# A change to a kernel

A Trainium2 kernel in raw Bass. Each change is traced through the code before it is run; then its result is given, and at the end why.

## The inputs

The reference program's inputs, by name, type and shape:

~~~text
L0_attn_hidden_states: float32 [8, 512, 128]
L0_attn_Wq: float32 [128, 128]
L0_attn_bq: float32 [128]
L0_attn_Wk: float32 [128, 128]
L0_attn_bk: float32 [128]
L0_attn_Wv: float32 [128, 128]
L0_attn_bv: float32 [128]
L0_attn_Wo: float32 [384, 128]
L0_attn_bo: float32 [128]
L0_attn_Wg: float32 [128, 3]
L0_attn_bg: float32 [3]
L0_attn_Wc: float32 [512, 128]
L0_attn_bc: float32 [128]
L0_attn_Ws: float32 [128, 1]
L0_attn_bs: float32 [1]
L0_ffn_Wq: float32 [1024, 128]
L0_ffn_keys: float32 [8, 32, 2, 64]
L0_ffn_W_down: float32 [8192, 128]
L0_ffn_W_up: float32 [8192, 128]
~~~

## The kernel

This version passes the check below. Parts that the changes do not touch are left out, as marked.

~~~python
from contextlib import ExitStack
import concourse.bass as bass
from concourse import mybir
from concourse.alu_op_type import AluOpType as ALU
F32 = mybir.dt.float32
BF16 = mybir.dt.bfloat16
ACT = mybir.ActivationFunctionType
AX_X = mybir.AxisListType.X
P = 128
RATIO = 4
SELECT_K = 64
WINDOW = 32
# ... lines 13 to 15 left out
HEADS = 8
# ... lines 17 to 19 left out
VECS = 2 * HEADS
SLOTS = 22
PAIRS = [(5, 0), (6, 0), (7, 0), (0, 7), (0, 6), (0, 5), (0, 4), (0, 3), (0, 2), (0, 1), (2, 0),
# ... lines 23 to 26 left out
CANDS = len(PAIRS)
THIRDS = CANDS - 1 - 2 * SLOTS
TWO = 2 * CANDS
# ... lines 30 to 32 left out
for slot in range(SLOTS):
    held = PAIRS[slot:CANDS - 1:SLOTS]
# ... lines 35 to 54 left out
HALF_H = HEADS // 2
def program(nc, x, wq, bq, wk, bk, wv, bv, wo, bo, wg, bg, wc, bc, ws, bs,
            ffn_wq, ffn_keys, ffn_down, ffn_up, out):
    B, L, D = x.shape
    assert D == P and L % P == 0 and B % 2 == 0
    TB = L // P
    TILES = B * TB
# ... lines 62 to 66 left out
    LAST = 2
    SCALE = float((D // N_HEADS) ** -0.5)
    HK = HEADS * KEYS
    assert TB == 4 and BLOCKS == P and TB * WKEYS + CS <= 512 and 2 * HK <= 512
    ctx = ExitStack()
    with ctx:
# ... lines 73 to 105 left out
        fwq_sb = sb("fwq_sb", [P, HEADS, D])
        keys_sb = sb("keys_sb", [P, 2, P])
        keysT = sb("keysT", [P, HEADS, 2, KEYS])
# ... lines 109 to 114 left out
        rank_sum = sb("rank_sum", [P, HALF_H, CANDS])
        rank_first = sb("rank_first", [P, HALF_H])
        gaps_of = sb("gaps_of", [P, HALF_H, CANDS])
# ... lines 118 to 176 left out
        gap = [sb(f"gap{i}", [P, HEADS, CANDS]) for i in range(4)]
        slot_gap = sb("slot_gap", [P, HEADS, SLOTS])
        last8 = [sb(f"last8_{i}", [P, HEADS, 8]) for i in range(2)]
        past = sb("past", [P, HEADS, CANDS])
        side = sb("side", [P, HEADS, CANDS], BF16)
        sideT = sb("sideT", [P, L], BF16)
        squareT = sb("squareT", [P, L], BF16)
        out_by = sb("out_by", [P, HEADS, CANDS])
        drop = sb("drop", [P, HEADS, CANDS])
        den = [sb(f"den{i}", [P, HEADS]) for i in range(2)]
        rden = [sb(f"rden{i}", [P, HEADS]) for i in range(2)]
        prob = [sb(f"prob{i}", [P, HEADS, CANDS]) for i in range(2)]
        wgt = [sb(f"wgt{i}", [P, HEADS, CANDS]) for i in range(2)]
        wgt4 = sb("wgt4", [P, HEADS // 2, CANDS])
        wgt2 = [sb(f"wgt2_{i}", [P, 2, CANDS]) for i in range(2)]
        last_drop = sb("last_drop", [P, HEADS, CANDS])
        last_y = sb("last_y", [P, TB, D])
# ... lines 194 to 197 left out
        tanh_f = sb("tanh_f", [P, TB, D])
        tanh1_f = sb("tanh1_f", [P, TB, D])
        half_f = sb("half_f", [P, TB, D])
        y1 = sb("y1", [P, TB, D])
        y3 = sb("y3", [P, TB, D])
# ... lines 203 to 227 left out
        out_by_done, drop_done, prob_done, sum_done, rden_done = (
            sem(n) for n in ("out_by_done", "drop_done", "prob_done", "sum_done", "rden_done"))
        half_out = sem("half_out")
        wgt_done, wgt4_done, wgt2_done, c_ready, c_out = (
            sem(n) for n in ("wgt_done", "wgt4_done", "wgt2_done", "c_ready", "c_out"))
        last_past, last_square, last_kept, last_wgt = (
            sem(n) for n in ("last_past", "last_square", "last_kept", "last_wgt"))
        late_act, last_act, last_norm, last_step, last_done = (
            sem(n) for n in ("late_act", "last_act", "last_norm", "last_step", "last_done"))
        last_moments = [sem("last_moments0"), sem("last_moments1")]
        act_done, f_ready, tanh_done, f_out = sem("act_done"), sem("f_ready"), sem("tanh_done"), sem("f_out")
# ... lines 239 to 248 left out
        y_step, y_free, y_done, y_stored = sem("y_step"), sem("y_free"), sem("y_done"), sem("y_stored")
# ... lines 250 to 272 left out
        def _(sp):
# ... lines 274 to 280 left out
            for k, src in enumerate([bs[0:1], bg[0:1], bg[1:2], bg[2:3]]):
                sp.dma_start(bz_sb[k * B:(k + 1) * B, :],
                             src.rearrange("(a n) -> a n", a=1).to_broadcast([B, 1])).then_inc(zw_in, 16)
# ... lines 284 to 300 left out
            def store_y(b):
                sp.wait_ge(y_done, b + 1)
# ... lines 303 to 309 left out
            for k in range(TB // LAST):
                sp.wait_ge(last_done, k + 1)
                sp.dma_start(out_v[:, bass.ds(TILES - TB + LAST * k, LAST), :], last_y[:, bass.ts(k, LAST), :]
                             ).then_inc(y_stored, 16)
            sp.wait_ge(y_stored, 16 * (B - 1 + TB // LAST))
        @block.gpsimd
        def _(pool):
# ... lines 317 to 344 left out
            def place_constants():
# ... lines 346 to 350 left out
                nc.gpsimd.memset(unit_col[:, TWO:TWO + 1], (CANDS / 2 - TOPK) / (OWN - CANDS / 2))
                nc.gpsimd.tensor_copy(unit_col[:, 0:TWO], ident[:, 0:TWO])
                nc.gpsimd.tensor_scalar(part_neg[:, :, :], part_id[:, :, 0:TWO], -1.0, None, ALU.mult)
                nc.gpsimd.tensor_scalar(own_block[:, :], ident[:, 0:TWO], OWN, None, ALU.mult)
                place(2, nc.gpsimd.memset(neg_block[:, :], -0.5))
                nc.gpsimd.affine_select(out=neg_block[:, 0:CANDS], in_=neg_block[:, 0:CANDS], compare_op=ALU.is_ge,
                                        fill=0.0, base=CANDS - 1, pattern=[[0, CANDS]], channel_multiplier=-1)
                place(3, nc.gpsimd.affine_select(out=neg_block[:, CANDS:TWO], in_=neg_block[:, CANDS:TWO],
                                                 compare_op=ALU.is_ge, fill=0.0, base=-CANDS, pattern=[[0, CANDS]],
                                                 channel_multiplier=1))
                place(PLACES, nc.gpsimd.tensor_tensor(own_block[:, :], own_block[:, :], neg_block[:, :], ALU.add))
            for g, (b0, b1) in enumerate(NORM_GROUPS):
# ... lines 363 to 368 left out
                nc.gpsimd.tensor_tensor(prod1[:, t], mv1[:, t, 0], rstd1[:, t], ALU.mult).then_inc(pool_step, 1)
                pool.wait_ge(pool_step, 3 * g + 3)
                nc.gpsimd.tensor_scalar(nmr1[:, t], prod1[:, t], -1.0, None, ALU.mult).then_inc(norm1_ready, 1)
                pool.wait_ge(norm1_ready, g + 1)
                for b in range(b0, b1):
                    if b in POOL_NORMS:
                        for t in range(TB * b, TB * b + TB):
                            last = nc.gpsimd.tensor_scalar(xn_all[:, t, :], x_sb[:, t, :], rstd1[:, t:t + 1],
                                                           nmr1[:, t:t + 1], ALU.mult, ALU.add)
# ... lines 378 to 380 left out
            def order_constants():
                nc.gpsimd.memset(ones16[:, :], 1.0)
                nc.gpsimd.tensor_scalar(half_diag[:, :], ident[:, :], 0.5, None, ALU.mult)
# ... lines 384 to 389 left out
            def past_of(n):
# ... lines 391 to 393 left out
                nc.gpsimd.tensor_tensor(past[:, :, :], gap[n % 4][:, :, :],
                                        last8[n % 2][:, :, 7:8].to_broadcast([P, HEADS, CANDS]),
                                        ALU.subtract).then_inc(past_done, 1)
            def count_matrix():
                pool.wait_ge(ahead_done, 1)
                nc.gpsimd.tensor_tensor(count_q32[0:TWO, :], ahead[0:TWO, :], neg_block[0:TWO, :], ALU.mult)
                nc.gpsimd.tensor_tensor(count_q[0:TWO, :], ahead[0:TWO, :], neg_block[0:TWO, :],
                                        ALU.mult).then_inc(count_q_done, 1)
            def square_of(n):
# ... lines 403 to 405 left out
                nc.gpsimd.tensor_tensor(squareT[0:TWO, :], sideT[0:TWO, :], sideT[0:TWO, :], ALU.mult).then_inc(square_done, 1)
            def drop_of(n):
                pool.wait_ge(out_by_done, n + 1)
                if n >= 1:
                    pool.wait_ge(prob_done, n)
                nc.gpsimd.tensor_tensor(drop[:, :, :], gap[n % 4][:, :, :], out_by[:, :, :],
                                        ALU.add).then_inc(drop_done, 1)
            def weigh(n):
                pool.wait_ge(rden_done, n + 1)
                w = wgt[n % 2]
                nc.gpsimd.tensor_tensor(w[:, :, :], prob[n % 2][:, :, :],
                                        rden[n % 2][:, :].unsqueeze(2).to_broadcast([P, HEADS, CANDS]),
                                        ALU.mult).then_inc(wgt_done, 1)
            def add_halves(n):
                pool.wait_ge(wgt_done, n + 1)
                w = wgt[n % 2]
                nc.gpsimd.tensor_tensor(wgt4[:, :, :], w[:, 0:HEADS // 2, :], w[:, HEADS // 2:HEADS, :],
# ... lines 423 to 429 left out
            def gelu_times_weights(b):
                pool.wait_ge(c_out, b + 1)
                if b >= 1:
                    pool.wait_ge(f_ready, b)
                nc.gpsimd.tensor_tensor(actT[:, :], geluT[:, bass.ts(b, L)], c_sb[:, :],
                                        ALU.mult).then_inc(act_done, 1)
# ... lines 436 to 446 left out
            def normalise_gates():
                pool.wait_ge(gate_inv, 1)
                nc.gpsimd.tensor_tensor(gates[:, :, :, :].rearrange("p g t b -> p g (t b)"), gsig[:, :, :],
                                        gnorm[:, :].unsqueeze(1).to_broadcast([P, 3, TILES]),
                                        ALU.mult).then_inc(gate_step, 1)
                pool.wait_ge(gate_step, 5)
            def scale_probs(b):
                pool.wait_ge(rinv_done, b + 1)
                nc.gpsimd.tensor_tensor(rgate[:, 0:TB], rinv[:, 0:TB],
                                        gates[:, WIN, :, bass.ds(b, 1)].rearrange("p t a -> p (t a)"), ALU.mult)
                nc.gpsimd.tensor_tensor(rgate[:, TB:TB + 2], rinv[:, TB:TB + 2],
                                        gates[:, COMP:SEL + 1, 0, bass.ds(b, 1)].rearrange("p g a -> p (g a)"),
                                        ALU.mult).then_inc(rgate_done, 1)
                pool.wait_ge(rgate_done, b + 1)
                nc.gpsimd.tensor_tensor(p_win[:, :, :], p_win[:, :, :],
                                        rgate[:, 0:TB].unsqueeze(2).to_broadcast([P, TB, WKEYS]), ALU.mult)
                nc.gpsimd.tensor_tensor(p_cs[:, 0:BLOCKS], p_cs[:, 0:BLOCKS],
                                        rgate[:, TB:TB + 1].to_broadcast([P, BLOCKS]), ALU.mult)
                nc.gpsimd.tensor_tensor(p_cs[0:SELECT_K, BLOCKS:CS], p_cs[0:SELECT_K, BLOCKS:CS],
                                        rgate[0:SELECT_K, TB + 1:TB + 2].to_broadcast([SELECT_K, SELECT_K]),
                                        ALU.mult).then_inc(p_scaled, 1)
            def norm2(b):
                pool.wait_ge(squares2, b + 1)
                nc.gpsimd.tensor_scalar(var2[:, :], sq2[:, :], 1.0 / D, 4e-6, ALU.mult, ALU.add).then_inc(norm2_step, 1)
                pool.wait_ge(norm2_step, b + 1)
                nc.gpsimd.tensor_tensor(rstd2[:, :], var2[:, :], neg_half[:, 0:TB], ALU.pow).then_inc(norm2_ready, 1)
            def gate_silu(b):
                pool.wait_ge(f_out, b + 1)
                if b >= 1:
                    pool.wait_ge(y_step, 2 * b)
                nc.gpsimd.tensor_tensor(y1[:, :, :], tanh1_f[:, :, :], half_f[:, :, :], ALU.mult).then_inc(y_step, 1)
            def gate_attention(b):
                pool.wait_ge(y_step, 2 * b + 1)
                pool.wait_ge(s_done, b + 1)
                if b >= 1:
                    pool.wait_ge(y_done, b)
                nc.gpsimd.tensor_tensor(y3[:, :, :], y1[:, :, :], s_norm[b % 2][:, :, :],
                                        ALU.mult).then_inc(y_step, 1)
            def add_input(b):
                pool.wait_ge(y_step, 2 * b + 2)
                pool.wait_ge(y_free, b + 1)
                nc.gpsimd.tensor_tensor(y_sb[:, :, :], y3[:, :, :], x_sb[:, bass.ts(b, TB), :],
                                        ALU.add).then_inc(y_done, 1)
            def turn(n):
# ... lines 491 to 513 left out
                    drop_of(n - 3)
                    add_halves(n - 4)
                    add_quarters(n - 4)
                    square_of(n - 2)
                    norm2(b - 1)
                else:
                    past_of(n - 2)
                    if b >= 2:
                        gate_attention(b - 2)
                    weigh(n - 4)
                    drop_of(n - 3)
                    add_halves(n - 4)
                    square_of(n - 2)
                    add_quarters(n - 4)
                    if b >= 2:
                        add_input(b - 2)
            count_matrix()
            order_constants()
            past_of(0)
            past_of(1)
            square_of(0)
            add_one()
            drop_of(0)
            square_of(1)
            sum_gates()
            normalise_gates()
            for n in range(TB, TILES):
                turn(n)
            past_of(TILES - 2)
            drop_of(TILES - 3)
            weigh(TILES - 4)
            square_of(TILES - 2)
            scale_probs(B - 1)
            add_halves(TILES - 4)
            add_quarters(TILES - 4)
            drop_of(TILES - 2)
            weigh(TILES - 3)
            add_halves(TILES - 3)
            add_quarters(TILES - 3)
            gate_silu(B - 2)
            gate_attention(B - 2)
            def last_variances(k):
                t = slice(LAST * k, LAST * k + LAST)
                pool.wait_ge(last_moments[k], 2)
                nc.gpsimd.tensor_scalar(var2[:, t], mv2[:, t, 1], 1.0, 4e-6, ALU.mult, ALU.add).then_inc(last_moments[k], 1)
                pool.wait_ge(last_moments[k], 3)
                nc.gpsimd.tensor_tensor(rstd2[:, t], var2[:, t], neg_half[:, t], ALU.pow).then_inc(last_moments[k], 1)
            add_input(B - 2)
            pool.wait_ge(s_done, B - 1)
            last_variances(0)
            last_variances(1)
        @block.scalar
        def _(act):
            act.dma_start(keys_sb[:, :, :], ffn_keys.rearrange("(t h) k s c -> (h k) t (s c)", t=2)).then_inc(keys_in, 16)
            for half in range(2):
                act.dma_start(fwq_sb[half * DKEY:(half + 1) * DKEY, :, :],
                              ffn_wq[bass.ts(half, HEADS * DKEY), :].rearrange("(h c) d -> c h d", h=HEADS)
                              ).then_inc(fwq_in, 16)
            def norm_rows(b):
                act.wait_ge(norm1_ready, 1 + [b0 <= b < b1 for b0, b1 in NORM_GROUPS].index(True))
                for t in range(TB * b, TB * b + TB):
                    last = nc.scalar.activation(xn_all[:, t, :], x_sb[:, t, :], ACT.Identity,
                                                bias=nmr1[:, t:t + 1], scale=rstd1[:, t:t + 1])
                last.then_inc(xn_done[b % 2], 1)
            act.wait_ge(consts, CONSTS)
            for at, length, i, j, di, dj in pair_runs(HALF_V):
                chosen = bass.AP(ident, (i * TOPK + j) % P, [[P, P], [0, 2], [di * TOPK + dj, length]])
                last = nc.scalar.activation(
                    expert_of[:, i // HALF_V, :].rearrange("p (k c) -> p k c", k=2)[:, :, at:at + length],
                    chosen, ACT.Copy)
            last.then_inc(expert_of_done, 1)
            def side_of(n):
                if n < TILES - 1:
                    act.wait_ge(past_done, n + 1)
                else:
                    act.wait_ge(last_past, 1)
                if n >= 1:
                    act.wait_ge(sideT_ready, n)
                nc.scalar.activation(side[:, :, :], past[:, :, :], ACT.Sign).then_inc(side_done, 1)
            def out_by_of(n):
                act.wait_ge(count_ready, n + 1)
                if n >= 1:
                    act.wait_ge(drop_done, n)
                nc.scalar.activation(out_by[:, :, :].rearrange("p h c -> p (h c)"), f_bank[:, 0:HEADS * CANDS], ACT.Relu,
                                     scale=OUT_SCALE).then_inc(out_by_done, 1)
            def take_sides(n):
                act.wait_ge(sideT_ready, n + 1)
                if n >= 1:
                    act.wait_ge(count_ready, n)
                src = f_bank if n < TILES - 1 else t_bank
                nc.scalar.activation(sideT[0:TWO, :], src[0:TWO, :], ACT.Copy).then_inc(sideT_out, 1)
            def take_topT(n):
                act.wait_ge(topT_ready, n + 1)
                nc.scalar.activation(topT[:, :], t_bank[:, 0:2 * P], ACT.Copy).then_inc(topT_out, 1)
            def take_gaps(n):
                act.wait_ge(gap_ready, n + 1)
                if n >= 4:
                    act.wait_ge(drop_done, n - 3)
                nc.scalar.activation(gap[n % 4][:, :, :].rearrange("p h c -> p (h c)"), t_bank[:, 0:HEADS * CANDS],
                                     ACT.Copy).then_inc(gap_out, 1)
# ... lines 614 to 628 left out
            for b in range(B):
                act.wait_ge(xt_full, b + 1)
                nc.scalar.activation(xT_all[:, bass.ts(b, L)], scratch[b % 2][:, :], ACT.Copy).then_inc(xt_out, 1)
                if b == 0:
                    act.wait_ge(consts, 3)
                    act.wait_ge(zw_in, 16 * ZW_DMAS)
                    for r in range(B):
                        last = nc.scalar.activation(zw_rows[:, r, :, r], zw_sb[:, :], ACT.Copy)
                    last.then_inc(zw_done, 1)
                if b == 3:
                    act.wait_ge(w_late, 16 * LATE_DMAS)
                    centre_outputs()
                if b == 4:
                    act.wait_ge(experts_ready, 1)
                    nc.scalar.activation(downT[:, :], c_bank[:, 0:TWO], ACT.Copy)
                    nc.scalar.activation(up_sb[:, :], c_bank[0:TWO, 2 * P:3 * P], ACT.Copy).then_inc(experts_in, 1)
                    nc.scalar.activation(ahead[0:TWO, :], c_bank[0:TWO, P:P + TWO], ACT.Sign,
                                         bias=half_col[0:TWO, 0:1]).then_inc(ahead_done, 1)
                    take_topT(0)
                if b + 2 in ACT_NORMS:
                    norm_rows(b + 2)
                if b == 5:
                    take_gaps(0)
            act.wait_ge(z_ready, 1)
            nc.scalar.activation(z_sb[:, :], z_bank[0:4 * B, :], ACT.Identity, bias=bz_sb[:, 0:1]).then_inc(z_done, 1)
            take_topT(1)
            side_of(0)
            take_gaps(1)
            act.wait_ge(count_full, 1)
            nc.scalar.activation(count_s[0:TWO + 1, :], c_bank[0:TWO + 1, P:P + TWO], ACT.Copy).then_inc(count_in, 1)
            for b in range(B):
                act.wait_ge(side_full, b + 1)
                nc.scalar.activation(geluT[:, bass.ts(b, L)], side_bank[b % 2][0:TWO, :],
                                     ACT.Gelu).then_inc(side_out, 1)
            act.wait_ge(w_late, 16 * LATE_DMAS)
            nc.scalar.activation(bqs_sb[:, :], bq_sb[:, :], ACT.Copy, scale=SCALE).then_inc(bqs_done, 1)
            act.wait_ge(bqs_done, 1)
            act.wait_ge(gate_ready, 1)
# ... lines 667 to 673 stand in the diff
                    act.wait_ge(wgt_done, n - 1)
                    act.wait_ge(rden_done, n - 1)
# ... lines 676 to 685 stand in the diff
                    src = scratch[m_unit(b, k) % 2][0:dst.shape[0], cols:cols + dst.shape[1]]
                    if bias is None:
                        last = nc.scalar.activation(dst, src, ACT.Copy)
                    else:
                        last = nc.scalar.activation(dst, src, ACT.Identity, bias=bias[:, 0:1], scale=scale)
                last.then_inc(unit_out, 1)
            def row_squares(b):
                act.wait_ge(out_ready, b + 1)
                for j in range(TB):
                    last = nc.scalar.activation(spare[:, j, :], out_bank[:, bass.ts(j, D)], ACT.Square,
                                                accum_out=sq2[:, j:j + 1])
                last.then_inc(squares2, 1)
            def norm_attention(b):
                act.wait_ge(norm2_ready, b + 1)
                if b >= 2:
                    act.wait_ge(y_step, 2 * (b - 2) + 2)
                for j in range(TB):
                    last = nc.scalar.activation(s_norm[b % 2][:, j, :], out_bank[:, bass.ts(j, D)], ACT.Copy,
                                                scale=rstd2[:, j:j + 1])
                last.then_inc(s_done, 1)
            def weights_out(b):
                act.wait_ge(c_ready, TB * b + TB)
                if b >= 1:
                    act.wait_ge(act_done, b)
                nc.scalar.activation(c_sb[:, :], c_bank[0:TWO, :], ACT.Copy).then_inc(c_out, 1)
            def silu_parts(b):
                act.wait_ge(f_ready, b + 1)
                if b >= 1:
                    act.wait_ge(y_step, 2 * b - 1)
                f_v = (e_bank if b < B - 2 else last_f)[:, :].rearrange("p (t d) -> p t d", t=TB)
                nc.scalar.activation(tanh_f[:, :, :], f_v, ACT.Tanh, scale=0.5).then_inc(tanh_done, 1)
                nc.scalar.activation(half_f[:, :, :], f_v, ACT.Copy, scale=0.5)
                act.wait_ge(tanh_done, b + 1)
                nc.scalar.activation(tanh1_f[:, :, :], tanh_f[:, :, :], ACT.Identity, bias=1.0).then_inc(f_out, 1)
            def take_queries(b):
# ... lines 721 to 728 left out
            def last_exps(n):
# ... lines 730 to 733 left out
                act.wait_ge(wgt_done, n - 1)
                nc.scalar.activation(prob[n % 2][:, :, :], (drop if n < TILES - 1 else last_drop)[:, :, :], ACT.Exp,
                                     scale=-1.0).then_inc(prob_done, 1)
# ... lines 737 to 740 left out
            def last_tanh(k):
                act.wait_ge(f_ready, B + k)
                if k == 0:
                    act.wait_ge(y_step, 2 * (B - 2) + 1)
                t = slice(LAST * k, LAST * k + LAST)
                f_v = (last_f if k else f_bank)[:, :].rearrange("p (t d) -> p t d", t=TB)[:, t, :]
                nc.scalar.activation(tanh_f[:, t, :], f_v, ACT.Tanh, scale=0.5).then_inc(f_out, 1)
            def last_norms(k):
                act.wait_ge(last_moments[k], 5)
                for j in range(LAST * k, LAST * k + LAST):
                    half = nc.scalar.activation(s_norm[(B - 1) % 2][:, j, :], last_out[k][:, bass.ts(j, D)], ACT.Identity,
                                                bias=nmr2[:, j:j + 1], scale=rstd2[:, j:j + 1])
                half.then_inc(last_norm, 1)
# ... lines 754 to 788 left out
            def turn(n):
                b, j = divmod(n, TB)
                if j == 0:
                    out_by_of(n - 3)
                    unit(b - 1, U_V, [(vcs[:, :], 0, bv_sb, 1.0)])
                    take_topT(n - 1)
# ... lines 795 to 799 left out
                    take_gaps(n - 1)
                    block_exps(b - 1)
                    take_window_values(b - 1)
                    exps(n - 3)
                    take_block_values(b - 1)
                elif j == 1:
                    out_by_of(n - 3)
                    take_topT(n - 1)
                    pick_matrix(b)
                    side_of(n - 2)
                    take_gaps(n - 1)
                    take_window_probs(b - 1)
                    take_sides(n - 2)
                    take_block_probs(b - 1)
                    if b >= 2:
                        silu_parts(b - 2)
                    exps(n - 3)
                    take_queries(b)
                elif j == 2:
                    out_by_of(n - 3)
                    side_of(n - 2)
                    take_topT(n - 1)
                    row_squares(b - 1)
                    take_sides(n - 2)
                    take_gaps(n - 1)
                    unit(b, U_KW, [(kw[:, :], 0, bk_sb, 1.0)])
                    exps(n - 3)
                    unit(b, U_VW, [(vw[:, :], 0, bv_sb, 1.0)])
                else:
                    take_topT(n - 1)
                    out_by_of(n - 3)
                    unit(b, U_SEL, [(xsel[:, :], 0, None, 1.0)])
                    side_of(n - 2)
                    take_gaps(n - 1)
                    norm_attention(b - 1)
                    unit(b, U_SELT, [(csT[:, BLOCKS:CS], 0, None, 1.0)])
                    take_sides(n - 2)
# ... lines 837 to 843 stand in the diff
            take_topT(2)
            take_sides(0)
            side_of(1)
            unit(0, U_KW, [(kw[:, :], 0, bk_sb, 1.0)])
            take_gaps(2)
            out_by_of(0)
            take_masks()
            unit(0, U_VW, [(vw[:, :], 0, bv_sb, 1.0)])
            take_rank()
            pick_matrix(0)
            take_sides(1)
            unit(0, U_COMP, [(csT[:, 0:BLOCKS], 0, bc_sb, 1.0)])
            unit(0, U_SEL, [(xsel[:, :], 0, None, 1.0)])
            unit(0, U_SELT, [(csT[:, BLOCKS:CS], 0, None, 1.0)])
            exps(0)
# ... lines 859 to 869 stand in the diff
            unit(B - 1, U_V, [(vcs[:, :], 0, bv_sb, 1.0)])
            side_of(TILES - 1)
            take_window_values(B - 1)
            out_by_of(TILES - 2)
            take_sides(TILES - 1)
            last_squares()
            take_block_values(B - 1)
            take_window_probs(B - 1)
            take_block_probs(B - 1)
            silu_parts(B - 2)
            last_exps(TILES - 2)
# ... lines 881 to 888 stand in the diff
                for j in range(TB):
                    last = nc.vector.bn_stats(st[:, j, :], src(j))
                last.then_inc(counter, 1)
                dve.wait_ge(counter, before + 1)
                for j in range(TB):
                    last = nc.vector.bn_aggr(mv[:, j, :], st[:, j, :])
                last.then_inc(done, 1)
            def row_stats(b):
                t = TB * b
                stats_of(lambda j: x_sb[:, t + j, :], st1[:, t:t + TB, :], mv1[:, t:t + TB, :], stats1, b, mean1)
            dve.wait_ge(consts, 2)
            for at, length, i, j, di, dj in pair_runs():
                last = nc.vector.tensor_tensor(rank_sum[:, :, at:at + length],
                                               bass.AP(ident, i, [[P, P], [2 * TOPK, HALF_H], [di, length]]),
                                               bass.AP(ident, TOPK + j, [[P, P], [2 * TOPK, HALF_H], [dj, length]]),
                                               ALU.add)
            last.then_inc(gaps_step, 1)
            nc.vector.tensor_tensor(rank_first[:, :], bass.AP(ident, 0, [[P, P], [2 * TOPK, HALF_H]]),
                                    bass.AP(ident, TOPK, [[P, P], [2 * TOPK, HALF_H]]), ALU.add).then_inc(gaps_step, 1)
            dve.wait_ge(x_in[0], 16)
            row_stats(0)
            dve.wait_ge(x_in[1], 16)
            row_stats(1)
            dve.wait_ge(consts, 3)
            dve.wait_ge(keysT_ready, 1)
            for half in range(2):
                c = slice(half * DKEY, (half + 1) * DKEY)
                last = nc.vector.tensor_copy(keysT[c, :, half, :], f_bank[c, 0:HK].rearrange("p (h k) -> p h k", k=KEYS))
            last.then_inc(keysT_out, 1)
            dve.wait_ge(norm1_ready, 1)
            for t in range(TB):
                last = nc.vector.tensor_scalar(xn_all[:, t, :], x_sb[:, t, :], rstd1[:, t:t + 1],
                                               nmr1[:, t:t + 1], ALU.mult, ALU.add)
            last.then_inc(xn_done[0], 1)
            dve.wait_ge(gaps_step, 2)
            nc.vector.tensor_tensor(gaps_of[:, :, :], rank_first[:, :].unsqueeze(2).to_broadcast([P, HALF_H, CANDS]),
# ... lines 925 to 930 left out
            def invert_sums(n):
                d = n % 2
                dve.wait_ge(prob_done, n + 1)
                if summed(n):
                    if n >= 2:
                        dve.wait_ge(rden_done, n - 1)
                    nc.vector.tensor_reduce(den[d][:, :], prob[d][:, :, :], AX_X, ALU.add).then_inc(sum_done, 1)
                    dve.wait_ge(sum_done, sums_until(n))
                if n >= 2:
                    dve.wait_ge(wgt_done, n - 1)
                nc.vector.reciprocal(rden[d][:, :], den[d][:, :]).then_inc(rden_done, 1)
# ... lines 942 to 967 left out
            def gaps_of_pairs(n):
# ... lines 969 to 971 left out
                first = t_bank[:, 0:HEADS * CANDS].rearrange("p (h c) -> p h c", c=CANDS)[:, :, 0:SLOTS]
                nc.vector.tensor_tensor(slot_gap[:, :, :], first, gap[n % 4][:, :, SLOTS:2 * SLOTS],
                                        ALU.min).then_inc(slot_gap_done, 1)
            def gaps_of_thirds(n):
                dve.wait_ge(slot_gap_done, 2 * n + 1)
                third = t_bank[:, 0:HEADS * CANDS].rearrange("p (h c) -> p h c", c=CANDS)[:, :, 2 * SLOTS:CANDS - 1]
                nc.vector.tensor_tensor(slot_gap[:, :, 0:THIRDS], third, slot_gap[:, :, 0:THIRDS],
                                        ALU.min).then_inc(slot_gap_done, 1)
            def last_gaps(n):
# ... lines 981 to 983 left out
                for h in range(HEADS):
# ... lines 985 to 1112 left out
            def late_gelu():
                dve.wait_ge(c_ready, TILES - TB)
                dve.wait_ge(f_ready, B - 2)
                nc.vector.tensor_tensor(actT[:, :], geluT[:, bass.ts(B - 2, L)], c_bank[0:TWO, :],
                                        ALU.mult).then_inc(late_act, 1)
            def last_past_of(m):
                dve.wait_ge(last8_done, m + 1)
                dve.wait_ge(side_done, m)
                nc.vector.tensor_tensor(past[:, :, :], gap[m % 4][:, :, :],
                                        last8[m % 2][:, :, 7:8].to_broadcast([P, HEADS, CANDS]),
                                        ALU.subtract).then_inc(last_past, 1)
            def last_gelu(k):
                tiles = slice(LAST * k * P, (LAST * k + LAST) * P)
                bank = c_bank if k else last_c
                dve.wait_ge(c_ready, TILES - TB + LAST * (k + 1))
                if k == 0:
                    dve.wait_ge(f_ready, B - 1)
                nc.vector.tensor_tensor(actT[:, tiles], geluT[:, bass.ds(b * L + LAST * k * P, LAST * P)],
                                        bank[0:TWO, tiles], ALU.mult).then_inc(last_act, 1)
            def last_stats(k):
                tiles = range(LAST * k, LAST * k + LAST)
                if k == 0:
                    dve.wait_ge(half_out, 1)
                else:
                    dve.wait_ge(out_ready, B)
                for j in tiles:
                    last = nc.vector.bn_stats(st2[:, j, :], last_out[k][:, bass.ts(j, D)])
                last.then_inc(last_moments[k], 1)
                dve.wait_ge(last_moments[k], 1)
                for j in tiles:
                    last = nc.vector.bn_aggr(mv2[:, j, :], st2[:, j, :])
                last.then_inc(last_moments[k], 1)
            def last_means(k):
                t = slice(LAST * k, LAST * k + LAST)
                dve.wait_ge(last_moments[k], 4)
                nc.vector.scalar_tensor_tensor(nmr2[:, t], mv2[:, t, 0], -1.0, rstd2[:, t],
                                               ALU.mult, ALU.mult).then_inc(last_moments[k], 1)
            def last_weigh(m):
                dve.wait_ge(rden_done, m + 1)
                dve.wait_ge(wgt4_done, m - 1)
                nc.vector.tensor_tensor(wgt[m % 2][:, :, :], prob[m % 2][:, :, :],
                                        rden[m % 2][:, :].unsqueeze(2).to_broadcast([P, HEADS, CANDS]),
                                        ALU.mult).then_inc(last_wgt, 1)
            def last_half(k):
                t = slice(LAST * k, LAST * k + LAST)
                dve.wait_ge(f_ready, B + k)
                dve.wait_ge(last_norm, k + 1)
                if k == 0:
                    dve.wait_ge(y_step, 2 * (B - 1))
                f_v = (last_f if k else f_bank)[:, :].rearrange("p (t d) -> p t d", t=TB)[:, t, :]
                nc.vector.scalar_tensor_tensor(y1[:, t, :], f_v, 0.5, s_norm[b % 2][:, t, :],
                                               ALU.mult, ALU.mult).then_inc(last_step, 1)
            def last_finish(k):
# ... lines 1166 to 1177 stand in the diff
            invert_sums(n - 3)
            maxima(b)
            gaps_of_pairs(n)
            gaps_of_thirds(n)
            last_gaps(n)
            inverse_row_sums(b)
            last_past_of(n)
            invert_sums(n - 2)
            dve.wait_ge(count_ready, n + 1)
            nc.vector.scalar_tensor_tensor(last_drop[:, :, :].rearrange("p h c -> p (h c)"),
                                           t_bank[:, 0:HEADS * CANDS], OUT_SCALE,
                                           gap[n % 4][:, :, :].rearrange("p h c -> p (h c)"),
                                           ALU.mult, ALU.max).then_inc(last_kept, 1)
            invert_sums(n - 1)
            last_weigh(n - 1)
            invert_sums(n)
            last_weigh(n)
# ... lines 1195 to 1202 stand in the diff
            last_half(1)
            last_finish(1)
        @block.tensor
        def _(pe):
            mm = nc.tensor.matmul
            def transpose_keys():
                pe.wait_ge(keys_in, 16)
                for t in range(2):
                    last = nc.tensor.transpose(f_bank[:, bass.ts(t, P)], keys_sb[:, t, :], ident[:, :])
                last.then_inc(keysT_ready, 1)
            def fold_weights():
                pe.wait_ge(fwq_in, 16 * FWQ_DMAS)
                pe.wait_ge(keysT_out, 1)
                for h in range(HEADS):
                    last = mm(sim_bank[1][:, bass.ts(h, 2 * KEYS)], fwq_sb[:, h, :],
                              keysT[:, h, :, :].rearrange("p s k -> p (s k)"), start=True, stop=True)
                last.then_inc(fold_ready, 1)
            def fill(u, after=None):
                if u >= 2:
                    pe.wait_ge(unit_out, u - 1)
                if after is not None:
                    pe.wait_ge(unit_out, after + 1)
                return scratch[u % 2]
            def transpose_rows(b):
                pe.wait_ge(xn_done[b % 2], b // 2 + 1)
                if b >= 2:
                    pe.wait_ge(xt_out, b - 1)
                for j in range(TB):
                    last = nc.tensor.transpose(scratch[b % 2][:, bass.ts(j, P)], xn_all[:, TB * b + j, :], ident[:, :])
                last.then_inc(xt_full, 1)
            def logits(b):
                pe.wait_ge(xt_out, b + 1)
                return mm(z_bank[0:4 * B, :], zw_rows[:, b, :, :].rearrange("p g r -> p (g r)"),
                          xT_all[:, bass.ts(b, L)], start=(b == 0), stop=(b == B - 1))
            def hidden(b):
# ... lines 1238 to 1256 left out
            def pair_gaps(n):
                pe.wait_ge(topT_out, n + 1)
                for k in range(2):
                    last = mm(t_bank[:, bass.ts(k, HALF_H * CANDS)], topT[:, bass.ts(k, P)],
                              gaps_of[:, :, :].rearrange("p h c -> p (h c)"), start=True, stop=True)
                last.then_inc(gap_ready, 1)
            def transpose_sides(n):
                pe.wait_ge(side_done, n + 1)
                dst = f_bank if n < TILES - 1 else t_bank
                if n == TILES - 1:
                    pe.wait_ge(slot_gap_done, 2 * TILES)
                elif n >= 1:
                    pe.wait_ge(out_by_done, n)
                for k in range(HEADS // 2):
                    last = mm(dst[0:TWO, bass.ts(k, P)], side[:, 2 * k:2 * k + 2, :].rearrange("p h c -> p (h c)"),
                              ident16[:, :], start=True, stop=True)
                last.then_inc(sideT_ready, 1)
            def count_places(n):
                pe.wait_ge(sideT_out, n + 1)
                if n < TILES - 1:
                    pe.wait_ge(square_done, n + 1)
                else:
                    pe.wait_ge(last_square, 1)
                dst = f_bank if n < TILES - 1 else t_bank
                for k in range(HEADS // 2):
                    o = dst[:, bass.ts(k, TWO)]
                    mm(o, sideT[0:TWO + 1, bass.ts(k, P)], count_s[0:TWO + 1, :], start=True, stop=False)
                    last = mm(o, squareT[0:TWO, bass.ts(k, P)], count_q[0:TWO, :], start=False, stop=True)
                last.then_inc(count_ready, 1)
            def expert_weights(n):
                dst = last_c if TILES - TB <= n < TILES - LAST else c_bank
                if n == TILES - TB:
                    pe.wait_ge(sim_used, 2 * (TILES - 1))
                elif n == TILES - LAST:
                    pe.wait_ge(late_act, 1)
                elif n >= TB and n % TB == 0:
                    pe.wait_ge(c_out, n // TB)
                o = dst[0:TWO, bass.ts(n % TB, P)]
                if n < TILES - LAST:
                    pe.wait_ge(wgt2_done, n + 1)
                    last = nc.tensor.transpose(o, wgt2[n % 2][:, :, :].rearrange("p h c -> p (h c)"), ident[:, :])
                else:
                    pe.wait_ge(last_wgt, n - (TILES - LAST) + 1)
                    for h in range(0, HEADS, 2):
                        last = mm(o, wgt[n % 2][:, h:h + 2, :].rearrange("p h c -> p (h c)"),
                                  ident[:, :], start=(h == 0), stop=(h == HEADS - 2))
                last.then_inc(c_ready, 1)
            def experts_out(b):
                pe.wait_ge(act_done, b + 1)
                pe.wait_ge(p_exp, b + 2)
                for j in range(TB):
                    last = mm(e_bank[:, bass.ts(j, D)], actT[:, bass.ts(j, P)], up_sb[:, :], start=True, stop=True)
                last.then_inc(f_ready, 1)
            def last_experts(ready, tiles, dst):
                pe.wait_ge(*ready)
                for j in tiles:
                    last = mm(dst[:, bass.ts(j, D)], actT[:, bass.ts(j, P)], up_sb[:, :], start=True, stop=True)
                last.then_inc(f_ready, 1)
            def project_window(b, k, w):
                o = fill(m_unit(b, k))
                mm(o[:, 0:WTOK], w[:, :], xT_all[:, bass.ds(b * L, WTOK)],
                   start=True, stop=True).then_inc(unit_full, 1)
            def project_blocks(b):
                o = fill(m_unit(b, U_COMP))
                rows = xT_all[:, bass.ts(b, L)].rearrange("p (c r) -> p r c", r=RATIO)
                for r in range(RATIO):
                    last = mm(o[:, 0:BLOCKS], wc_sb[:, r, :], rows[:, r, :], start=(r == 0), stop=(r == RATIO - 1))
                last.then_inc(unit_full, 1)
            def project_selected(b):
                pe.wait_ge(pick_done, b + 1)
                o = fill(m_unit(b, U_SEL))
                for j in range(TB):
                    last = mm(o[0:SELECT_K, 0:D], pick[:, j, :],
                              xn_all[:, bass.ds(b * TB + j, 1), :].rearrange("p a d -> p (a d)"),
                              start=(j == 0), stop=(j == TB - 1))
                last.then_inc(unit_full, 1)
            def transpose_selected(b):
                o = fill(m_unit(b, U_SELT), m_unit(b, U_SEL))
                nc.tensor.transpose(o[:, 0:SELECT_K], xsel[:, :], ident[0:SELECT_K, 0:SELECT_K]).then_inc(unit_full, 1)
            def project_pairs(b):
                u = m_unit(b, U_QK)
                o = fill(u, u - 1)
# ... lines 1339 to 1383 left out
            def attention_out(b, tiles=range(TB)):
                if 0 in tiles:
                    pe.wait_ge(unit_out, m_unit(b, U_PTC) + 1)
                    if b >= 1:
                        pe.wait_ge(f_out, min(b, B - 2))
                    else:
                        pe.wait_ge(bo_put, 16 * TB)
                for j in tiles:
                    o = (out_bank if b < B - 1 else last_out[j // LAST])[:, bass.ts(j, D)]
# ... lines 1393 to 1560 left out
            attention_out(b, range(LAST))
            expert_weights(TILES - 3)
            attention_out(b, range(LAST, TB))
# ... lines 1564 to 1566 left out
            last_experts((last_act, 1), range(LAST), f_bank)
            pe.wait_ge(f_out, B - 1)
            last_experts((last_act, 2), range(LAST, TB), last_f)
# ... lines 1570 to 1587 left out
~~~

## The check

Each version is built for the chip and then run in the instruction-level simulator with its race detector on. The run must end, and the outputs must be finite and agree with the reference within bounds. A version can fail by a data race, a semaphore race, a deadlock, NaN or inf, wrong values, a read of memory that it has not written, or a refusal by the build. The simulator fills memory that was never written with NaN and refuses most reads of bytes that still belong to an earlier tile.

## Change 1, to the kernel above

~~~diff
--- before.py
+++ after.py
@@ -667,7 +667,7 @@
             nc.scalar.activation(gexp[:, :, :, :],
                                  z_bank[:, 0:4 * TILES].rearrange("p (t g b) -> p g t b", g=4, b=B)[:, 1:4, :, :],
                                  ACT.Exp, scale=-1.0).then_inc(gate_exp, 1)
-            def exps(n):
+            def exps(n, heads=range(HEADS)):
                 d = n % 2
                 act.wait_ge(drop_done, n + 1)
                 if n >= 2:
@@ -676,10 +676,11 @@
                 if summed(n):
                     nc.scalar.activation(prob[d][:, :, :], drop[:, :, :], ACT.Exp, scale=-1.0).then_inc(prob_done, 1)
                     return
-                for h in range(HEADS):
+                for h in heads:
                     last = nc.scalar.activation(prob[d][:, h, :], drop[:, h, :], ACT.Exp, scale=-1.0,
                                                 accum_out=den[d][:, h:h + 1])
-                last.then_inc(prob_done, 1)
+                if HEADS - 1 in heads:
+                    last.then_inc(prob_done, 1)
             def unit(b, k, outs):
                 act.wait_ge(unit_full, m_unit(b, k) + 1)
                 for dst, cols, bias, scale in outs:
@@ -837,7 +838,12 @@
                     unit(b, U_COMP, [(csT[:, 0:BLOCKS], 0, bc_sb, 1.0)])
                     if n == TILES - 1:
                         unit(b, U_QK, [(qcs[:, :], 0, bqs_sb, SCALE), (kcs[:, :], CS, bk_sb, 1.0)])
-                    exps(n - 3)
+                    if n == TILES - 1:
+                        exps(n - 3, range(HEADS // 2))
+                        take_topT(n)
+                        exps(n - 3, range(HEADS // 2, HEADS))
+                    else:
+                        exps(n - 3)
                     if n < TILES - 1:
                         unit(b, U_QK, [(qcs[:, :], 0, bqs_sb, SCALE), (kcs[:, :], CS, bk_sb, 1.0)])
             take_queries(0)
@@ -859,11 +865,10 @@
             unit(0, U_QK, [(qcs[:, :], 0, bqs_sb, SCALE), (kcs[:, :], CS, bk_sb, 1.0)])
             for n in range(TB, TILES):
                 turn(n)
-            take_topT(TILES - 1)
             out_by_of(TILES - 3)
+            take_gaps(TILES - 1)
             side_of(TILES - 2)
             window_exps(B - 1)
-            take_gaps(TILES - 1)
             block_exps(B - 1)
             take_sides(TILES - 2)
             last_exps(TILES - 3)
@@ -881,8 +886,8 @@
             last_exps(TILES - 1)
             last_tanh(0)
             last_norms(0)
+            last_norms(1)
             last_tanh(1)
-            last_norms(1)
         @block.vector
         def _(dve):
             def stats_of(src, st, mv, counter, before, done):
@@ -1166,12 +1171,10 @@
                 t = slice(LAST * k, LAST * k + LAST)
                 dve.wait_ge(last_step, 2 * k + 1)
                 dve.wait_ge(f_out, B + k)
-                if k == 0:
-                    dve.wait_ge(y_done, B - 1)
-                nc.vector.scalar_tensor_tensor(y3[:, t, :], tanh_f[:, t, :], 1.0, y1[:, t, :],
+                nc.vector.scalar_tensor_tensor(y1[:, t, :], tanh_f[:, t, :], 1.0, y1[:, t, :],
                                                ALU.add, ALU.mult).then_inc(last_step, 1)
                 dve.wait_ge(last_step, 2 * k + 2)
-                nc.vector.tensor_tensor(last_y[:, t, :], y3[:, t, :],
+                nc.vector.tensor_tensor(last_y[:, t, :], y1[:, t, :],
                                         x_sb[:, TB * b + LAST * k:TB * b + LAST * (k + 1), :],
                                         ALU.add).then_inc(last_done, 1)
             late_gelu()
@@ -1195,8 +1198,8 @@
             last_gelu(0)
             last_stats(0)
             last_stats(1)
+            last_means(0)
             last_gelu(1)
-            last_means(0)
             last_means(1)
             last_half(0)
             last_finish(0)
~~~

### Trace

1. Hunks in order.
 - `exps(n, heads)`: per-head loop over `heads`; `prob_done` only with head 7. Touches `prob[d]`, `den[d]`, `drop`.
 - ACT `turn(TILES - 1)`: `exps(TILES - 4)` in two halves with `take_topT(TILES - 1)` between (`t_bank`, `topT`, `topT_out`).
 - ACT tail: `take_topT` goes; `take_gaps(TILES - 1)` moves ahead of `side_of` and `window_exps` (`t_bank`, `gap[3]`, `gap_out`).
 - ACT end: `last_norms(1)` before `last_tanh(1)` (`last_out[1]`, `s_norm`, `last_norm`; `last_f`, `tanh_f`, `f_out`).
 - DVE `last_finish`: `y3` becomes `y1`, and the `y_done` wait goes.
 - DVE tail: `last_means(0)` before `last_gelu(1)` (`nmr2`, `last_moments[0]`).

2. Does the split keep the `prob_done` count? The heads are 0..3 and then 4..7. `if HEADS - 1 in heads` is false for the first and true for the second, so there is one increment, on the last activation. The repeated waits `drop_done >= TILES - 3`, `wgt_done >= TILES - 5` and `rden_done >= TILES - 5` are already met the second time. `accum_out=den[d][:, h:h + 1]` writes one column per head, so all eight are written. This holds on the per-head path. If `summed(TILES - 4)` were true, both calls would take the whole-tile branch and increment twice. The definition of `summed` is left out, so the page cannot settle that case.

3. Can `take_topT(TILES - 1)` wait for the second half of the exps? It waits for `topT_ready >= TILES`. On DVE, `invert_sums(n - 3)` after `late_gelu()` is tile TILES-4, since `last_past_of(n)` and `last_gaps(n)` there are for the last tile. That is a use of `prob_done` TILES-3. On Pool, `weigh(TILES - 4)` stands after the turns. So the visible users of the delayed count come after the turns. `late_gelu` needs `c_ready >= TILES - TB`, the weights of tile TILES-5, which use an earlier exp. The lines that make the last `top` and transpose it are left out; the printed lines show no cycle.

4. Is `topT` free? `take_gaps(TILES - 2)` precedes it in the same ACT turn and waits for `gap_ready >= TILES - 1`. That increment ends the `pair_gaps(TILES - 2)` matmuls which read `topT`. No write-after-read hazard arises.

5. Can the earlier `take_gaps(TILES - 1)` close a cycle or overwrite a live gap? Its `gap_ready >= TILES` comes from `pair_gaps(TILES - 1)`, whose own wait is `topT_out >= TILES`, now satisfied earlier. It writes `gap[3]`, last used for tile TILES-5. `act.wait_ge(drop_done, n - 3)` asks for TILES-4, which is completion of `drop_of(TILES - 5)`. If PE placed `transpose_sides(TILES - 2)` before `pair_gaps(TILES - 1)`, ACT would wait too early. PE's tail order is left out, so no finding rests on it. `out_by_of(TILES - 3)` still precedes it.

6. Does the DVE reorder starve `last_means(0)`? It needs `last_moments[0] >= 4`: two from `last_stats(0)` and two from Pool's `last_variances(0)`. Pool first passes `gate_attention(B - 2)`, `add_input(B - 2)` and `s_done >= B - 1`. None needs `last_act` 2, which `last_gelu(1)` produces. `last_means(1)` then makes `last_moments[1]` five: 2 + 2 + 1. `last_norms(1)` can therefore run before `last_tanh(1)` without a cycle. `last_experts((last_act, 2), ...)` waits for `f_out >= B - 1`, already given by `silu_parts(B - 2)`.

7. Is the `y1` reuse safe without the removed wait? The old wait protected `y3` while Pool's `add_input(B - 2)` read it, and the tail no longer writes `y3`. Pool's last reader of `y1` is `gate_attention(B - 2)`, which raises `y_step` to 2(B-1). `last_half(0)` waits for exactly that, and `last_half(1)` follows on DVE. In-place input and output are the same slice. `last_step` runs 1, 2, 3, 4 and the waits 1, 2, 3, 4 each order the dependent DVE operations. `last_y` and its `last_done` count are unchanged. This hunk closes.

8. What did the old ACT order also guarantee? `last_half(k)` reads `f_v` with `dve.wait_ge(f_ready, B + k)` and `dve.wait_ge(last_norm, k + 1)`. `last_tanh(k)` reads the same columns on ACT after the same `f_ready`. For k = 0, `last_tanh(0)` still precedes `last_norms(0)`, so `last_norm >= 1` puts the DVE read of `f_bank` behind the ACT read. For k = 1 the old order gave the same on `last_f`.

9. After the change `last_norms(1)` raises `last_norm` to 2 before `last_tanh(1)` is issued. With `f_ready` at B+1, DVE may issue `last_half(1)` on `last_f[:, 256:512]` while ACT runs Tanh on the same 256 columns. Does another wait separate them? `last_finish(0)` waits for `f_out >= B`, supplied by `last_tanh(0)`. The wait for `f_out >= B + 1`, supplied by `last_tanh(1)`, is in `last_finish(1)`, after `last_half(1)`. So no edge exists in either direction.

10. Do two reads matter? The Trainium skill's PSUM page says that ScalarE and VectorE reading one bank and quadrant together collide, reads against reads included, with wrong data returned. Both reads here span 128 partitions of one bank. The values themselves would agree in a plain data-flow sense, since PE finished writing before `f_ready`. Whether the detector counts read against read is not shown.

11. How near are the two in time? After `last_norms(0)`, DVE runs `last_half(0)` and two operations of `last_finish(0)`, about three 256-element operations. ACT runs two 128-element norms and then a 256-element Tanh. These are comparable lengths, so overlap is possible and not certain.

12. Weighing. The `y1`, `last_means` and `prob_done` changes close on printed waits, apart from the unseen `summed` and PE order. The one fault that printed lines show is the lost order between `last_tanh(1)` and `last_half(1)` on the `last_f` bank. It is a possible overlap, and its detection for two reads is uncertain. The forecast is a PSUM bank conflict, with a substantial chance of a pass if only conflicts involving a write are reported.

Verdict before the run: it fails with a data race (chance of passing: 47 in 100).

### Result

The version failed with a data race.

~~~text
PsumBankConflict: PSUM bank conflict (core 0): DVE READ(sim1) and the earlier Activation READ(sim1) both use PSUM bank 1, partitions 0-31, and nothing orders them: the earlier instruction is Activation instruction #759 and engine DVE is only synchronized with Activation instructions through #758.
Prior Instruction I-2249 : ACT Activation wait:S[f_ready]>=9 out=[dt.float32@tanh_f_set+256:[[512, 128], [1, 256]]] in=[dt.float32@sim1_set+256:[[512, 128], [1, 256]], 0, 0.5, 0] func=ActivationFunctionType.Tanh  update:S[f_out]++1
Current Instruction I-4987 : DVE TensorScalarPtr wait:S[last_norm]>=2 out=[dt.float32@y1_set+256:[[512, 128], [1, 256]]] in=[dt.float32@sim1_set+256:[[512, 128], [1, 256]], 0.5, dt.float32@s_norm1_set+256:[[512, 128], [1, 256]]] op0=AluOpType.mult reverse0=False op1=AluOpType.mult reverse1=False apply_transpose=False is_tensor_scalar_addr=False is_scalar_tensor_tensor=True is_tensor_tensor_scan=False negate_second_output=False  update:S[last_step]++1
~~~

## Trying a fix

Step 9 found this fault: #759 is the Tanh of `last_tanh(1)` on `sim1` columns 256 to 511, and DVE's `last_norm >= 2` reaches only #758. The repair makes `last_half(1)` wait for that Tanh; `f_out >= B + k` does so and keeps the new ACT order.

~~~diff
--- before.py
+++ after.py
@@ -1163,4 +1163,5 @@
                 dve.wait_ge(f_ready, B + k)
                 dve.wait_ge(last_norm, k + 1)
+                dve.wait_ge(f_out, B + k)
                 if k == 0:
                     dve.wait_ge(y_step, 2 * (B - 1))
~~~

`silu_parts` raises `f_out` to B-1 and the two `last_tanh` calls raise it to B and B+1, so each `last_half` now follows its Tanh. No cycle arises: `last_tanh(1)` needs `f_ready` B+1, which rests on `last_gelu(1)`, earlier on DVE. The in-place `y1` operations keep their `last_step` waits. What remains is a fault in the last operations or a wrong value that the stop hid, which seems unlikely. Chance of passing: 92 in 100.

The patched version passed the check.

The pass confirms the `f_out` wait and shows no second fault behind it; nothing was run on a chip. It cures the fault and keeps `last_norms(1)` first. `last_half(1)` again follows both `last_norms(1)` and `last_tanh(1)`, as it did before the change, so besides the overlap the wait also rules out a `last_half(1)` that ends before that Tanh begins. For k = 0 the wait adds no order, and the same wait in `last_finish` is now redundant. No run tested the other hunks alone.

## Why change 1 failed

Before the change, ACT ran `last_tanh(1)` before `last_norms(1)`, so the `last_norm` wait in `last_half(1)` covered the Tanh read too, without naming it. The rule comes from the message and the Trainium skill's PSUM page, which counts a ScalarE read against a VectorE read. By that page a chip would raise the collision and mostly return wrong data where the reads overlap in time.

The trace in hindsight. Step 9 decided it and holds. The result settles the doubt of steps 10 and 12: the checker does report two reads. It also shows that the overlap in time weighed in step 11 need not be certain, since the message objects that "nothing orders them". Steps 2, 3 and 5 rested in part on left-out lines (`summed`, the making of the last top, PE's tail). The patched version keeps those edits and passes, which shows no fault in them but tests none of them alone.

To carry over. When two calls on one engine are swapped, check for each wait of another engine on the moved increment which earlier accesses of the first engine it also covered. Two reads of one PSUM bank and quadrant, one by ScalarE and one by VectorE, need an order too.
